# A change to a kernel

A Trainium2 kernel in raw Bass. Each change is traced through the code before it is run; then its result is given, and at the end why.

## The inputs

From the reference program:

~~~python
kernel_name = 'mk_macaron_d2_jaxref_r8_4db2c9'
~~~

The reference program's inputs, by name, type and shape:

~~~text
L0_attn_hidden_states: float32 [2, 1024, 512]
L0_attn_qkv_w: float32 [12288, 512]
L0_attn_out_w: float32 [512, 4096]
L0_attn_gate_w: float32 [4096, 512]
L0_attn_norm_w: float32 [4096]
L0_ffn_W_base: float32 [512, 512]
L0_ffn_b_base: float32 [512]
L0_ffn_W_gate: float32 [8, 512]
L0_ffn_A: float32 [8, 16, 512]
L0_ffn_B: float32 [8, 512, 16]
L1_attn_wq: float32 [512, 512]
L1_attn_bq: float32 [512]
L1_attn_wk: float32 [512, 128]
L1_attn_bk: float32 [128]
L1_attn_wv: float32 [512, 128]
L1_attn_bv: float32 [128]
L1_ffn_Wq: float32 [64, 512]
L1_ffn_Wr: float32 [48, 64]
L1_ffn_aux_keys: float32 [128, 64]
L1_ffn_aux_values: float32 [128, 512]
L1_ffn_Wvd: float32 [32, 512]
L1_ffn_Wvu: float32 [512, 32]
L1_ffn_Wu1: float32 [128, 512]
L1_ffn_bu1: float32 [128]
L1_ffn_Wu2: float32 [1, 128]
L1_ffn_bu2: float32 [1]
L1_ffn_gate_w1: float32 []
L1_ffn_gate_bias: float32 []
L1_ffn_log_rel: float32 [128]
~~~

## The kernel

This version passes the check below. Parts that the changes do not touch are left out, as marked.

~~~python
from contextlib import ExitStack
import numpy as np
import concourse.bass as bass
from concourse import mybir
# ... lines 5 to 10 stand in the diff
P = 128
D = 512
KC = D // P
NT = 16
T = NT * P
B = 2
# ... lines 17 to 22 stand in the diff
GT = T // G
CH = GT // P
BOT, RDIM, NSLOT, VB = 64, 48, 128, 32
H, KV, HD = 32, 8, 16
REP = H // KV
QK = H + KV
NSPLIT = 6
KS = NSPLIT * HD
HALF = P // 2
VW = 32
SENTINEL, TAKEN, TAKEN_LINE = -3.0e38, -3.3e38, -3.2e38
LOW = -1.0e30
GELU_SCALE = float(np.sqrt(2.0 / np.pi))
def fixed_below(value, n):
    return type(value) is int and value < n
class Chain:
    def __init__(self, eng, sem):
        self.eng, self.sem, self.n, self.base = eng, sem, 0, 0
    def beside(self, ins):
        self.n += 1
        ins.then_inc(self.sem, 1)
    def __call__(self, ins):
        self.n += 1
        ins.then_inc(self.sem, 1)
        self.eng.wait_ge(self.sem, self.base + self.n)
def apart(eng, sem):
    eng.sem_inc(sem, 1)
def looped(chains, eng, start, stop, steps, body):
    (chain,) = chains if chains else (None,)
# ... lines 52 to 61 left out
def program(nc, a, out):
    ctx = ExitStack()
    with ctx:
        def sb(name, shape, dt=F32, where=ctx):
            return where.enter_context(nc.sbuf_tensor(name, shape, dt))
        sems = {}
        def sem(name):
            if name not in sems:
                sems[name] = ctx.enter_context(nc.semaphore(name))
            return sems[name]
        psum = ctx.enter_context(nc.psum_tensor("psum", [P, 8, 512], F32))
        bank = [psum[:, i, :] for i in range(8)]
# ... lines 74 to 76 left out
        ones = sb("ones", [P, P])
# ... lines 78 to 88 left out
        x_dram = nc.dram_tensor("x_kept", [NT, P, D], F32, kind="Internal").ap()
# ... lines 90 to 143 left out
        qkb = sb("qkb", [P, 2, QK, HD], where=actx)
        rot = sb("rot", [P, 2, QK, HD], where=actx)
        rg = sb("rg", [P, 2, 2, 384], where=actx)
        pr = sb("pr", [P, 2, 2, NSLOT], where=actx)
        prt = sb("prt", [P, 2, 2, NSLOT], where=actx)
        gc = sb("gc", [P, 2, 2, P], where=actx)
        gt = sb("gt", [P, 2, 2, P], where=actx)
        gg = sb("gg", [P, 2, P], where=actx)
        actx.close()
        rec = sb("rec", [P, 4, 2, 2], where=tctx)
        qs = sb("qs", [P, 2, TB, 2, KS], BF16, where=tctx)
        ks = sb("ks", [P, TB, KS], BF16, where=tctx)
        qst = sb("qst", [P, 4, 2, TB * P], BF16, where=tctx)
        kst = sb("kst", [P, 2, TB * P], BF16, where=tctx)
        qup = sb("qup", [P, 2, 2, TB * P], BF16, where=tctx)
        kup = sb("kup", [P, 2, TB * P // 2], BF16, where=tctx)
        vst = sb("vst", [P, 2, TB, VW], where=tctx)
        pp = sb("pp", [P, 8, 512], where=tctx)
        m1 = sb("m1", [P, 2, TB], where=tctx)
        nm = sb("nm", [P, 2, 2 * TB], BF16, where=tctx)
        nmt = sb("nmt", [4 * TB, P], BF16, where=tctx)
        pvs = xb[:, 1, :]
        qr = xb[:, 0, 0:2 * TB * HD].rearrange("p (t j d) -> p t j d", t=TB, j=2)
        kr = xn[:, 0, 0:TB * HD].rearrange("p (t d) -> p t d", t=TB)
        osb = sb("osb", [P, 512], where=tctx)
        oo = sb("oo", [P, 2, 4, 2, HD], where=tctx)
        tctx.close()
        lctx = ExitStack()
        l_xn = sb("l_xn", [P, 2, D], where=lctx)
# ... lines 173 to 184 stand in the diff
        dt_tab = sb("dt_tab", [P, 2, P], where=lctx)
        kdec = sb("kdec", [P, LH], where=lctx)
        bdec = sb("bdec", [P, LH], where=lctx)
        nwh = sb("nwh", [P, LH], where=lctx)
        qT = sb("qT", [P, 2, GT], where=lctx)
        kvt = sb("kvt", [P, 2, CH, 2, P], where=lctx)
        kT = sb("kT", [P, GT], where=lctx)
        gate = sb("gate", [P, GT], where=lctx)
        qd = sb("qd", [P, GT], where=lctx)
        ktok = sb("ktok", [P, GT], where=lctx)
        sc = sb("sc", [P, GT], where=lctx)
        kvs = sb("kvs", [P, CH, P], where=lctx)
        at = sb("at", [P, GT], where=lctx)
        at2 = sb("at2", [P, GT], where=lctx)
        y1 = sb("y1", [P, GT], where=lctx)
        y_hi = sb("y_hi", [P, GT], F32R, where=lctx)
        y_lo = sb("y_lo", [P, GT], F32R, where=lctx)
        rnorm = sb("rnorm", [P, NT], where=lctx)
        lctx.close()
        PHASES = ["ffn_a", "lin", "ffn_b", "mem_a", "att", "mem_b"]
        phase_done = {p: sem(f"{p}_done") for p in PHASES}
        x_loaded, consts_loaded = sem("x_loaded"), sem("consts_loaded")
        pe_steps, act_steps = sem("pe_steps"), sem("act_steps")
        dve_steps, pool_steps = sem("dve_steps"), sem("pool_steps")
        RAISED = {}
        for what in ("bn", "xn", "xt", "xhi", "xlo"):
            RAISED[what] = {p: NT for p in PHASES}
        for what in ("ve", "sd", "norm"):
            RAISED[what] = {p: 1 for p in PHASES}
# ... lines 214 to 228 left out
        def enter(eng, phase):
            if before(phase) is not None:
# ... lines 231 to 242 left out
        def stats_dve(dve, chain, phase):
# ... lines 244 to 246 left out
            chain(dve.tensor_tensor(d[:, :], stats[:, :, 1], stats[:, :, 4], ALU.subtract))
# ... lines 248 to 252 left out
            chain(dve.reciprocal(rstd[:, :], rstd[:, :]))
# ... lines 254 to 262 left out
        def norm_dve(dve, phase, t, s, first, buf=None):
            buf = xn if buf is None else buf
            if not first:
                dve.wait_ge(sem("xt"), past(phase, "xt") + t - 1)
            dve.tensor_scalar(buf[:, s, :], x[:, t, :], rstd[:, bass.ds(t, 1)], nmr[:, bass.ds(t, 1)],
                              ALU.mult, ALU.add).then_inc(sem("xn"), 1)
        def norm_act(act, t, s):
            act.activation(xn[:, s, :], x[:, t, :], ACT.Identity, scale=rstd[:, bass.ds(t, 1)],
                           bias=nmr[:, bass.ds(t, 1)]).then_inc(sem("xn"), 1)
# ... lines 272 to 275 left out
        def transpose_pe(pe, phase, t, s, first, ps, buf=None):
            buf = xn if buf is None else buf
# ... lines 278 to 283 left out
        def hi_act(act, phase, t, s, used, ps, xh=None):
            xh = xt_hi if xh is None else xh
            act.wait_ge(sem("xt"), past(phase, "xt") + t + 1)
            if used is not None:
                act.wait_ge(sem("used"), past(phase, "used") + used)
            act.activation(xh[:, s, :, :], ps[:, :].rearrange("p (k n) -> p k n", k=KC), ACT.Copy)\
               .then_inc(sem("xhi"), 1)
        def lo_dve(dve, phase, t, s, ps, xh=None, xl=None):
            xh, xl = (xt_hi, xt_lo) if xh is None else (xh, xl)
            dve.wait_ge(sem("xhi"), past(phase, "xhi") + t + 1)
            dve.tensor_tensor(xl[:, s, :, :], ps[:, :].rearrange("p (k n) -> p k n", k=KC),
                              xh[:, s, :, :].bitcast(F32), ALU.subtract).then_inc(sem("xlo"), 1)
        def product_pe(pe, ps, s, hi, lo, c0, c1_, xh=None, xl=None, stop=True):
            xh, xl = (xt_hi, xt_lo) if xh is None else (xh, xl)
# ... lines 298 to 304 left out
        def exists(n, limit):
            return type(n) is not int or 0 <= n < limit
# ... lines 307 to 373 left out
        def ffn_act(act, phase):
            def pair(q, r):
# ... lines 376 to 379 left out
                if exists(q, NP):
# ... lines 381 to 385 left out
                    act.activation(hwt[:, :, :], FFN_H[:, 0:2 * P].rearrange("p (s n) -> p s n", s=2), ACT.Copy)\
# ... lines 387 to 395 left out
        def ffn_dve(dve, chain, phase):
            def route(q, r):
# ... lines 398 to 400 left out
                apart(dve, sem("apart_dve"))
                chain.beside(dve.max(top[:, 0, :], lg[:, 0, 0:8]))
                chain(dve.max(top[:, 1, :], lg[:, 1, 0:8]))
                dve.tensor_tensor(lgm[:, :, :], lg[:, :, 0:8], top[:, :, 0:1].to_broadcast([P, 2, 8]), ALU.subtract)\
                   .then_inc(sem("lg"), 1)
                chain(dve.tensor_copy(rep[:, :, 0:2], top[:, :, 0:2]))
                apart(dve, sem("apart_dve"))
# ... lines 408 to 413 left out
                chain(dve.tensor_reduce(rsum[:, 0, :], rw[:, :, :], AX, ALU.add))
                chain(dve.reciprocal(rsum[:, 1, :], rsum[:, 0, :]))
# ... lines 416 to 440 left out
                if exists(q, NP):
                    route(q, r)
                if exists(q - 1, NP):
                    next_stats(q - 1)
            pairs(dve, chain, 2 * 11, pair)
            dve.wait_ge(sem("x"), past(phase, "x") + NT)
            dve.sem_inc(phase_done[phase], 1)
        QQ, KK, VV, GG = range(4)
        PJ = bank[0]
        PKV = [bank[1], bank[2]]
        TS, KVP, ATP = bank[3], bank[4], bank[5]
        OUTP = [bank[6], bank[7]]
        SLOTS = LH * G
        KINDS = ["q", "k", "v", "g", "o"]
        FIRST_TILES = [0, 1, 2, 3]
        TILES_IN = {(0, QQ): [4], (0, KK): [5], (0, VV): [6, 7],
                    (1, QQ): [8, 9], (1, KK): [10, 11, 12], (1, VV): [13, 14, 15]}
        def tiles_in(k, kind):
            return TILES_IN.get((k, kind), []) if type(k) is int else []
        def c_(c):
            return slice(c * P, (c + 1) * P)
        def heads(eng, chain, steps, slot):
            def head(h, first):
                for g in range(G):
                    slot(4 * h + g, h, g, h if g >= 1 else h - 1, h if g >= 2 else h - 1,
                         not first or g >= 1, not first or g >= 2, True)
            head(0, True)
            looped([chain] if chain else [], eng, 1, LH, steps, lambda h: head(h, False))
# ... lines 469 to 478 stand in the diff
                for w, xs in ((w_hi, xa_hi), (w_hi, xa_lo), (w_lo, xa_hi)):
                    for k in range(KC):
                        last = pe.matmul(PJ[:, :], w[:, kind, k, :], xs[:, k, g * GT:(g + 1) * GT],
                                         start=(n == 0), stop=(n == 3 * KC - 1))
                        n += 1
                last.then_inc(sem(f"proj_{KINDS[kind]}"), 1)
            def project_kv(half, h, g, between=None):
                if half == 0:
                    pe.wait_ge(sem("w_lo_k"), h + 1)
                    pe.wait_ge(sem("w_lo_v"), h + 1)
                for c in (0, 1):
                    t0 = g * GT + (2 * half + c) * P
                    n = 0
                    for xs, w in ((xa_hi, w_hi), (xa_lo, w_hi), (xa_hi, w_lo)):
                        for k in range(KC):
                            last = pe.matmul(PKV[half][:, c * 256:(c + 1) * 256].rearrange("p (a n) -> p a n", a=2),
                                             xs[:, k, t0:t0 + P], w[:, KK:VV + 1, k, :],
                                             start=(n == 0), stop=(n == 3 * KC - 1))
                            n += 1
                            if between and n % 6 == 2:
                                between(2 * c + n // 6)
                last.then_inc(sem("proj_kv"), 1)
            def turned(k, kind):
                later = tiles_in(k, kind)
                return (lambda n: turn(later[n]) if n < len(later) else None) if later else None
            def slot(k, h, g, h1, h2, has1, has2, has0):
                r, r1 = g % 2, (g + 1) % 2
                m, g1 = k - 1, (g - 1) % G
                if has0:
                    if has2:
                        pe.wait_ge(sem("act_g"), k - 1)
                    if fixed_below(h, 1):
                        pe.wait_ge(sem("xlo"), past("lin", "xlo") + CH * (g + 1))
                    project(QQ, h, g)
                    for t in tiles_in(k, QQ):
                        turn(t)
                if has1:
                    pe.wait_ge(sem("act_kv"), 2 * (m + 1))
                    if has2:
                        pe.wait_ge(sem("masked"), m)
                    for c in range(CH):
                        mm = pe.transpose(TS[:, c_(c)], kvt[:, r1, c, 0, :], ident[:, :])
                    mm.then_inc(sem("tr_k"), 1)
                if has0:
                    project_kv(0, h, g, turned(k, KK))
                if has1:
                    pe.wait_ge(sem("ktok_ready"), m + 1)
                    if has2:
                        pe.wait_ge(sem("kv_ready"), m)
# ... lines 528 to 533 stand in the diff
                        mm = pe.matmul(TS[:, c_(c)], kT[:, c_(c)], qT[:, r1, c_(c)], start=True, stop=True)
                    mm.then_inc(sem("score_ps"), 1)
                if has2:
                    pe.wait_ge(sem("w_lo_o"), h2 + 1)
                    pe.wait_ge(sem("y_lo_ready"), k - 1)
                def output(c):
                    u = 4 * (k - 2) + c
                    if fixed_below(u, 2):
                        pe.wait_ge(sem("xlo"), past("lin", "xlo") + NT)
                    if not fixed_below(u, 2):
                        pe.wait_ge(sem("acc_done"), u - 1)
                    for n, (l, w) in enumerate(((y_hi, ow_hi), (y_hi, ow_lo), (y_lo, ow_hi))):
                        mm = pe.matmul(OUTP[c % 2][:, :], l[:, c_(c)], w[:, :], start=(n == 0), stop=(n == 2))
                    mm.then_inc(sem("out_ps"), 1)
                if has0:
                    project_kv(1, h, g, output if has2 else turned(k, VV))
                elif has2:
                    for c in range(CH):
                        output(c)
                if has1:
                    if has0:
                        pe.wait_ge(sem("act_q"), k + 1)
                    else:
                        pe.wait_ge(sem("act_g"), k - 1)
                    project(GG, h1, g1)
                    pe.wait_ge(sem("masked"), m + 1)
                    pe.wait_ge(sem("qd_ready"), m + 1)
                    pe.wait_ge(sem("kv_ready"), m + 1)
                    if has2:
                        pe.wait_ge(sem("at_ready"), m)
                    for c in range(CH):
                        state = (c - 1) % CH if c or g1 % 2 else None
                        pe.matmul(ATP[:, c_(c)], kvt[:, r1, c, 1, :], sc[:, c_(c)], start=True, stop=state is None)
                        if state is not None:
                            mm = pe.matmul(ATP[:, c_(c)], kvs[:, state, :], qd[:, c_(c)], start=False, stop=True)
                    mm.then_inc(sem("at_ps"), 1)
            heads(pe, None, 0, slot)
            pe.wait_ge(sem("sq_done"), SLOTS)
            pe.wait_ge(sem("act_g"), SLOTS)
            for t in range(NT):
                mm = pe.matmul(bank[0][:, 2 * t:2 * t + 2], sq[:, t * P:(t + 1) * P], ones[:, 0:2],
                               start=True, stop=True)
            mm.then_inc(sem("ss_ps"), 1)
        def lin_act(act):
            stats_act(act, "lin")
# ... lines 579 to 585 stand in the diff
                if h is not None:
                    over, times = {4: ("out_ps", 4 * G), KK: ("proj_kv", 2 * G), VV: ("proj_kv", 2 * G)}.get(
                        kind, (f"proj_{KINDS[kind]}", G))
                    act.wait_ge(sem(over), times * (h + 1))
                if kind == 4:
# ... lines 591 to 598 stand in the diff
            def slot(k, h, g, h1, h2, has1, has2, has0):
                r, r1 = g % 2, (g + 1) % 2
                m = k - 1
                more = has0 and not (type(h) is int and h == LH)
                if has0:
                    for t in tiles_in(k, QQ):
                        hi(t)
                    act.wait_ge(sem("proj_q"), k + 1)
# ... lines 607 to 613 stand in the diff
                    act.wait_ge(sem("tr_k"), m + 1)
                    if has2:
                        act.wait_ge(sem("score_ps"), m)
                    act.activation(kT[:, :], TS[:, :], ACT.Copy).then_inc(sem("kT_ready"), 1)
                if has0:
                    for half, kind in ((0, KK), (1, VV)):
                        for t in tiles_in(k, kind):
# ... lines 621 to 627 stand in the diff
                        whi(VV, h + 1, h)
                if has1:
# ... lines 630 to 636 stand in the diff
                    if has2:
                        act.wait_ge(sem("sq_done"), m)
                    act.activation(at[:, :], ATP[:, :], ACT.Copy).then_inc(sem("at_ready"), 1)
                    if has2:
                        act.wait_ge(sem("out_ps"), 4 * m)
                        if g == 1 and has0:
                            whi(4, h, h - 1)
                    act.wait_ge(sem("y1_ready"), m + 1)
                    act.activation(y_hi[:, :], y1[:, :], ACT.Copy, scale=nwh[:, bass.ds(h1, 1)])\
                       .then_inc(sem("y_hi_ready"), 1)
            heads(act, None, 0, slot)
            act.wait_ge(sem("ss_ve"), 1)
# ... lines 649 to 665 stand in the diff
                r1 = (g + 1) % 2
                m, g1 = k - 1, (g - 1) % G
                for t in tiles_in(k, QQ) + tiles_in(k, KK):
                    normalise(t)
                if has1:
                    dve.wait_ge(sem("act_kv"), 2 * (m + 1))
                    if has2:
                        dve.wait_ge(sem("kv_ps"), m)
                        dve.wait_ge(sem("at_ps"), m)
                    dve.tensor_scalar(ktok[:, :].rearrange("p (c n) -> p c n", c=CH), kvt[:, r1, :, 0, :],
                                      kdec[:, bass.ds(h1, 1)], None, ALU.mult).then_inc(sem("ktok_ready"), 1)
                    dve.wait_ge(sem("tab_loaded"), 16 * (h1 + 1))
                    dve.wait_ge(sem("act_q"), m + 1)
                    dve.tensor_tensor(qd[:, :].rearrange("p (c n) -> p c n", c=CH),
                                      qT[:, r1, :].rearrange("p (c n) -> p c n", c=CH),
                                      dt_tab[:, 1, :].unsqueeze(1).to_broadcast([P, CH, P]), ALU.mult)\
                       .then_inc(sem("qd_ready"), 1)
                    dve.wait_ge(sem("kv_ps"), m + 1)
                    for c in range(CH - g1 % 2):
                        if g1 % 2 == 0 and c == 0:
                            chain(dve.tensor_copy(kvs[:, 0, :], KVP[:, c_(0)]))
                        else:
                            chain(dve.scalar_tensor_tensor(kvs[:, c, :], kvs[:, (c - 1) % CH, :],
                                                           bdec[:, bass.ds(h1, 1)], KVP[:, c_(c)],
                                                           ALU.mult, ALU.add))
                    dve.sem_inc(sem("kv_ready"), 1)
                    dve.wait_ge(sem("score_ps"), m + 1)
                    dve.tensor_tensor(sc[:, :].rearrange("p (c n) -> p c n", c=CH),
# ... lines 694 to 699 stand in the diff
                    if fixed_below(k, 3):
                        dve.wait_ge(sem("acc_zero"), 1)
                    for c in range(CH):
                        u = 4 * (k - 2) + c
                        tt = ((g - 2) % G) * CH + c
# ... lines 705 to 711 stand in the diff
                        dve.wait_ge(sem("y_hi_ready"), m)
                    dve.scalar_tensor_tensor(y1[:, :], gate[:, :], 1.0, at[:, :], ALU.add, ALU.mult)\
                       .then_inc(sem("y1_ready"), 1)
                    dve.wait_ge(sem("y_hi_ready"), m + 1)
# ... lines 716 to 722 stand in the diff
                              1.0 / (LH * P), EPS, ALU.mult, ALU.add).then_inc(sem("ss_ve"), 1)
            dve.wait_ge(sem("ss_sd"), 1)
            chain(dve.reciprocal(rnorm[:, :], rnorm[:, :]))
            for n in range(XL):
                dve.wait_ge(sem(f"x_back{n}"), 16)
            with dve.Fori(0, G) as g:
                for c in range(CH):
                    t = CH * g + c
                    dve.scalar_tensor_tensor(x[:, t, :], x[:, t, :], rnorm[:, bass.ds(t, 1)], x_in[:, t, :],
                                             ALU.mult, ALU.add).then_inc(sem("lin_x"), 1)
                for c in range(CH):
                    dve.wait_ge(sem("lin_x"), CH * g + (c + 1))
                    bn_dve(dve, "ffn_b", CH * g + c)
# ... lines 736 to 752 stand in the diff
                if fixed_below(k, 3) and has2:
# ... lines 754 to 767 stand in the diff
                    chain(pool.tensor_tensor(part, part, at2[:, :], ALU.add))
                    pool.wait_ge(sem("y1_ready"), m + 1)
                    pool.sem_inc(sem("sq_done"), 1)
            heads(pool, chain, 8, slot)
        def lin_sync(sp):
            sp.dma_start(kdec[:, :], a["kdec"]).then_inc(sem("lin_consts"), 16)
            sp.dma_start(bdec[:, :], a["bdec"]).then_inc(sem("lin_consts"), 16)
            sp.dma_start(nwh[:, :], a["norm_w"]).then_inc(sem("lin_consts"), 16)
            sp.dma_start(w_raw[:, :, :, :], a["w_heads"][0]).then_inc(sem("w_loaded"), 16)
            sp.dma_start(ow_raw[:, :], a["ow_heads"][0]).then_inc(sem("ow_loaded"), 16)
            sp.dma_start(dt_tab[:, :, :], a["decay"][0]).then_inc(sem("tab_loaded"), 16)
            sp.dma_start(x_dram.rearrange("t p n -> p t n"), x[:, :, :]).then_inc(sem("x_kept"), 16)
            def head(n):
                sp.wait_ge(sem("w_lo_g"), n)
                sp.dma_start(w_raw[:, :, :, :], a["w_heads"][n]).then_inc(sem("w_loaded"), 16)
                sp.wait_ge(sem("w_lo_o"), n)
                sp.dma_start(ow_raw[:, :], a["ow_heads"][n]).then_inc(sem("ow_loaded"), 16)
                sp.wait_ge(sem("masked"), 4 * n)
                sp.wait_ge(sem("qd_ready"), 4 * n)
                sp.dma_start(dt_tab[:, :, :], a["decay"][n])\
                  .then_inc(sem("tab_loaded"), 16)
            with sp.Fori(1, LH) as n:
                head(n)
            sp.wait_ge(sem("w_lo_g"), LH)
            sp.dma_start(w_raw[:, :, :, :], a["w_heads"][0]).then_inc(sem("w_loaded"), 16)
            sp.wait_ge(sem("proj_g"), SLOTS)
            for n in range(XL):
                w = NT // XL
                sp.dma_start(x_in[:, n * w:(n + 1) * w, :],
# ... lines 797 to 825 left out
        def mem_prep_act(act):
            act.wait_ge(sem("mp_rk"), 1)
            act.activation(small[0:RDIM, P:2 * P], bank[0][0:RDIM, 0:NSLOT], ACT.Copy).then_inc(sem("mp_rk_sb"), 1)
            act.wait_ge(sem("mp_v2"), 1)
            act.activation(v2t[0:VB, :], bank[1][0:VB, 0:NSLOT], ACT.Copy).then_inc(sem("mp_v2_sb"), 1)
            act.wait_ge(sem("mp_m"), 1)
            act.activation(small2[0:BOT, 0:P], bank[2][0:BOT, 0:NSLOT], ACT.Copy).then_inc(sem("mp_m_sb"), 1)
            act.wait_ge(sem("mp_v3"), 1)
            act.activation(v3[:, :], bank[3][:, :], ACT.Copy).then_inc(sem("mp_v3_sb"), 1)
            for k in range(KC):
                act.wait_ge(sem("mp_w"), k + 1)
                act.activation(kc(W1F)[:, k, 0:P], bank[4 + k][:, 0:P], ACT.Copy, scale=float(1 / np.sqrt(RDIM)))\
                   .then_inc(act_steps, 1)
                act.activation(kc(W1F)[:, k, P:2 * P], bank[4 + k][:, P:2 * P], ACT.Copy, scale=float(1 / np.sqrt(BOT)))\
                   .then_inc(act_steps, 1)
            act.wait_ge(act_steps, 2 * KC)
            for n, (raw, hi, _) in enumerate(MEM_SPLITS):
                act.activation(hi, raw, ACT.Copy).then_inc(sem("mem_hi"), 1)
        def split_att_act(act):
            act.wait_ge(sem("att_loaded"), ATT_LOADED)
            for raw, hi, _ in ATT_SPLITS:
                act.activation(hi, raw, ACT.Copy).then_inc(sem("att_hi"), 1)
        def split_lo_pool(pool, splits, name):
            for n, (raw, hi, lo) in enumerate(splits):
                pool.wait_ge(sem(f"{name}_hi"), n + 1)
                pool.tensor_tensor(lo, raw, hi.bitcast(F32), ALU.subtract).then_inc(sem(f"{name}_lo"), 1)
        MEM_A = [psum[:, 2:4, :], psum[:, 4:6, :]]
        MEM_Y = [bank[6], bank[7]]
        def mem_pe(pe, phase):
            pe.wait_ge(sem("ls"), past(phase, "ls") + 1)
            pe.matmul(MEM_Y[0][:, 0:2], ones[:, :], lsum[:, 0:2], start=True, stop=True).then_inc(sem("lm"), 1)
# ... lines 857 to 884 left out
        def mem_act(act, phase):
            act.wait_ge(sem("vh"), past(phase, "vh") + 1)
            act.activation(lv[:, :], lv[:, :], ACT.Ln, bias=1.0, accum_out=lsum[:, 0:1]).then_inc(sem("lv"), 1)
            def pair(q, r):
                if exists(q - 1, NP):
# ... lines 890 to 892 left out
                    act.activation(prt[:, 1 - r, :, :], MEM_A[1 - r][:, :, 384:512], ACT.Copy).then_inc(sem("prt"), 1)
# ... lines 894 to 898 left out
                if exists(q - 1, NP):
                    act.wait_ge(sem("learned"), past(phase, "learned") + q)
                    act.activation(th1[:, 1 - r, :], lrn[:, 1 - r, :], ACT.Tanh, scale=0.5).then_inc(sem("t1"), 1)
                    for s in (0, 1):
# ... lines 903 to 905 left out
                        act.activation(xb[:, s, :], x[:, t, :], ACT.Identity, scale=hr[:, bass.ds(t, 1)],
                                       bias=hn[:, bass.ds(t, 1)]).then_inc(sem("xb"), 1)
                    act.wait_ge(sem("u"), past(phase, "u") + q)
                    act.activation(th2[:, 1 - r, :], uu[:, 1 - r, :], ACT.Tanh, scale=0.5).then_inc(sem("t2"), 1)
                if exists(q, NP):
                    act.wait_ge(sem("cubic"), past(phase, "cubic") + q + 1)
                    act.activation(gt[:, r, :, :], gc[:, r, :, :], ACT.Tanh, scale=GELU_SCALE).then_inc(sem("gt"), 1)
# ... lines 913 to 921 left out
        def mem_pool(pool, chain, phase):
            def cubic(q, r):
# ... lines 924 to 928 left out
                apart(pool, sem("apart_pool"))
# ... lines 930 to 940 left out
            def gate_in(q, r):
                pool.wait_ge(sem("t1"), past(phase, "t1") + q + 1)
                apart(pool, sem("apart_pool"))
                chain(pool.tensor_scalar(gu_in[:, :], th1[:, r, :], 1.25, 1.25, ALU.mult, ALU.add))
                chain(pool.tensor_tensor(gu_in[:, :], gu_in[:, :], nv[:, bass.ds(2 * q, 2)], ALU.add))
                for s1, s2, op0, op1 in ((0.0, 5.0, ALU.max, ALU.min), (-0.5, 1.0 / 1.5, ALU.add, ALU.mult),
                                         (0.0, 1.0, ALU.max, ALU.min)):
                    apart(pool, sem("apart_pool"))
                    chain(pool.tensor_scalar(gu_in[:, :], gu_in[:, :], s1, s2, op0, op1))
                apart(pool, sem("apart_pool"))
# ... lines 951 to 960 left out
        def mem_dve(dve, chain, phase):
# ... lines 962 to 967 left out
            dve.sem_inc(sem("ls"), 1)
            dve.wait_ge(sem("lm"), past(phase, "lm") + 1)
            chain(dve.tensor_scalar(mean1[:, 0:1], MEM_Y[0][:, 0:1], 1.0 / T, 1e-6, ALU.mult, ALU.add))
            chain(dve.reciprocal(mean1[:, 1:2], mean1[:, 0:1]))
            dve.tensor_scalar(nv[:, :], lv[:, :], mean1[:, 1:2], 0.5, ALU.mult, ALU.mult).then_inc(sem("nv"), 1)
            dve.wait_ge(sem("nv"), past(phase, "nv") + 1)
            def learned(q, r):
                dve.wait_ge(sem("gelu"), past(phase, "gelu") + q + 1)
                chain(dve.tensor_reduce(gm[:, 0, :], gg[:, :, :], AX, ALU.add))
                dve.tensor_scalar(lrn[:, r, :], gm[:, 0, :], sc3[:, 0:1], None, ALU.add).then_inc(sem("learned"), 1)
            def route(q, r):
# ... lines 979 to 985 left out
                apart(dve, sem("apart_dve"))
                for s, done in ((0, chain.beside), (1, chain)):
                    done(dve.max(mtop[:, s, :], rg[:, r, s, 0:P]))
                apart(dve, sem("apart_dve"))
# ... lines 990 to 995 left out
                dve.tensor_reduce(nmx[:, r, :], am, AX, ALU.max, negate=True).then_inc(sem("am"), 1)
            def add(q, r):
# ... lines 998 to 1000 left out
                chain(dve.reciprocal(gm[:, 3, :], psm[:, r, :]))
# ... lines 1002 to 1024 left out
            dve.sem_inc(phase_done[phase], 1)
# ... lines 1026 to 1050 left out
        def qkv_pool(pool):
            def tile(t, s, first, last, pos):
# ... lines 1053 to 1056 left out
                for half in (0, 1):
                    lo_, hi_ = half * (HD // 2), (1 - half) * (HD // 2)
# ... lines 1059 to 1070 left out
        def qkv_dve(dve, chain):
# ... lines 1072 to 1112 left out
            dve.sem_inc(sem("att_qkv"), 1)
# ... lines 1114 to 1135 left out
        def att_pe(pe):
# ... lines 1137 to 1173 left out
            def maxima(kv, d):
# ... lines 1175 to 1182 left out
                apart(pe, sem("apart_pe"))
# ... lines 1184 to 1214 left out
            def step(kv, st):
                if (e := at_step(st, -15, 16)) is not None:
# ... lines 1217 to 1221 left out
                for i in range(4):
                    if i == 2:
                        for j, offset in ((0, -14), (1, -10)):
                            if (dq := at_step(st, offset, TB)) is not None:
# ... lines 1226 to 1236 left out
                if (d := at_step(st, 11, TB)) is not None:
                    turn_out(kv, d)
                if (d := at_step(st, -3, TB)) is not None:
                    maxima(kv, d)
            walk(None, pe, 0, step)
        def att_act(act):
            act.wait_ge(sem("att_qkv"), 1)
            def keys(kv, e):
# ... lines 1245 to 1250 left out
                act.activation(kst[0:KS, e % 2, :], TRB[0:KS, :], ACT.Copy).then_inc(sem("stack_sb"), 1)
            def queries(kv, d, j):
# ... lines 1253 to 1258 left out
                act.activation(qst[0:KS, d % 4, j, :], TRB[0:KS, :], ACT.Copy).then_inc(sem("stack_sb"), 1)
            def step(kv, st):
                g, e = SPAN * kv + st, at_step(st, -15, 16)
                if exists(g, SPAN * KV):
                    for i in range(4):
# ... lines 1264 to 1266 left out
                        act.activation(pp[:, 4 * (st % 2) + i, :], ST[i % 2][:, :], ACT.Exp, scale=0.25)\
                           .then_inc(sem("probs"), 1)
                        if i == 0 and e is not None:
                            keys(kv, e)
                elif e is not None:
                    keys(kv, e)
                for j, offset in ((0, -14), (1, -10)):
                    if (d := at_step(st, offset, TB)) is not None:
                        queries(kv, d, j)
                d = at_step(st, 8, TB)
                if d is not None and exists(4 * kv + d, UNITS):
# ... lines 1278 to 1280 left out
                    act.activation(pvs[:, :], PV[:, :], ACT.Copy).then_inc(sem("pv_sb"), 1)
                d = at_step(st, 11, TB)
                if d is not None and exists(4 * kv + d, UNITS):
# ... lines 1284 to 1287 left out
                    act.activation(osb[:, :], TR[:, :], ACT.Copy).then_inc(sem("out_read"), 1)
                d = at_step(st, -3, TB)
                if d is not None and exists(4 * kv + d, UNITS):
# ... lines 1291 to 1294 left out
                    act.activation(nmt[:, :], TRB[0:2 * PAIR * TB, 0:P], ACT.Copy).then_inc(sem("nmt_ready"), 1)
            walk(None, act, 0, step)
        def att_dve(dve, chain):
            def step(kv, st):
                d, pos = (st + 12) // TB, (st + 12) % TB
                u = 4 * kv + d
                if exists(u, UNITS):
                    if pos == 0 and not fixed_below(u, 1):
                        dve.wait_ge(sem("nm_ready"), u)
                    for i in range(2 * pos, 2 * pos + 2):
                        dve.wait_ge(sem("score2"), 16 * u + (i + 1))
                        dve.tensor_reduce(m1[:, i // TB, i % TB:i % TB + 1], SB[i % 2].rearrange("p h n -> p (h n)"),
                                          AX, ALU.max).then_inc(sem("max_read"), 1)
                if pos == TB - 1 and exists(u, UNITS):
# ... lines 1309 to 1313 left out
                    dve.scalar_tensor_tensor(nm[:, 1, :], flat_m, -1.0, nm[:, 0, :], ALU.mult, ALU.subtract)\
                       .then_inc(sem("nm_ready"), 1)
                d = at_step(st, 12, TB)
                if d is not None and exists(4 * kv + d, UNITS):
# ... lines 1318 to 1321 left out
                    dve.reciprocal(rec[:, :, :, :].rearrange("p i j h -> p i (j h)"),
# ... lines 1323 to 1332 left out
            dve.sem_inc(phase_done["att"], 1)
        def att_pool(pool, chain):
            pool.wait_ge(sem("att_qkv"), 1)
            def stack(src, res, row, order):
                (h0, *hs), (m0, *ms), (l0,) = order
                apart(pool, sem("apart_pool"))
                chain(pool.tensor_copy(row(h0), src))
                chain(pool.tensor_tensor(res, src, row(h0), ALU.subtract))
                apart(pool, sem("apart_pool"))
                chain(pool.tensor_copy(row(m0), res))
                chain(pool.tensor_tensor(row(l0), res, row(m0), ALU.subtract))
                for i, first in [(i, h0) for i in hs] + [(i, m0) for i in ms]:
                    apart(pool, sem("apart_pool"))
                    chain(pool.tensor_copy(row(i), row(first)))
            def add(kv, d):
# ... lines 1348 to 1356 left out
                view = x[:, b * TB:(b + 1) * TB, bass.ds((kv + d // 4) * (REP * HD) + d % 2 * (PAIR * HD), PAIR * HD)]
                pool.tensor_tensor(view, view, oo[:, :, :, :, :].rearrange("p h i j d -> p (h i) (j d)"), ALU.add)\
                    .then_inc(sem("out_added"), 1)
            def queries(kv, e, pair):
# ... lines 1361 to 1363 left out
                stack(qk[:, t0:t0 + TB, bass.ds(kv * REP + PAIR * pair, PAIR), :], qr,
                      lambda i: qs[:, pair, :, :, i * HD:(i + 1) * HD], ((0, 2, 5), (1, 3), (4,)))
                pool.sem_inc(sem("q_stacked"), 1)
            def slot(kv, e):
# ... lines 1368 to 1370 left out
                stack(qk[:, t0:t0 + TB, bass.ds(H + kv, 1), :].rearrange("p t h d -> p t (h d)"), kr,
                      lambda i: ks[:, :, i * HD:(i + 1) * HD], ((0, 1, 4), (2, 3), (5,)))
                pool.sem_inc(sem("k_stacked"), 1)
# ... lines 1374 to 1378 left out
                apart(pool, sem("apart_pool"))
                chain(pool.tensor_copy(vst[:, e, :, 0:HD], vv[:, t0:t0 + TB, bass.ds(kv, 1), :]
                                       .rearrange("p t h d -> p t (h d)")))
                pool.sem_inc(sem("v_ready"), 1)
                add(kv, 2 * e - 3)
            def head(kv):
                slot(kv, 0)
                slot(kv, 1)
# ... lines 1387 to 1390 left out
        def att_sync(sp):
            def keys_up(kv, e):
                n = 2 * kv + e
                sp.wait_ge(sem("stack_sb"), TURNS * n + 1)
                if not fixed_below(n, 2):
                    apart(sp, sem("apart_sp"))
                    sp.wait_ge(sem("score2"), 32 * (n - 1))
                apart(sp, sem("apart_sp"))
                sp.dma_start(kup[HALF:P, e, :], kst[0:HALF, e, 512:1024]).then_inc(sem("k_up"), 16)
            def queries_up(kv, d, j):
                u = 4 * kv + d
                sp.wait_ge(sem("stack_sb"), stacks_done(kv, d, j))
                if not fixed_below(u, 2):
                    apart(sp, sem("apart_sp"))
                    sp.wait_ge(sem("score2"), 16 * (u - 1))
                apart(sp, sem("apart_sp"))
                sp.dma_start(qup[HALF:P, d % 2, j, :], qst[0:HALF, d, j, :]).then_inc(sem("q_up"), 16)
            def maxima(kv, d):
# ... lines 1409 to 1412 left out
                apart(sp, sem("apart_sp"))
# ... lines 1414 to 1449 left out
        def _(act):
# ... lines 1451 to 1454 left out
            for raw, hi, _ in FFN_SPLITS:
                act.activation(hi, raw, ACT.Copy).then_inc(sem("ffn_hi"), 1)
            act.wait_ge(consts_loaded, 16)
            act.activation(identb[:, :], ident[:, :], ACT.Copy).then_inc(sem("identb_ready"), 1)
# ... lines 1459 to 1500 left out
        def _(dve):
            chain = Chain(dve, dve_steps)
            chain(dve.memset(ones[:, :], 1.0))
# ... lines 1504 to 1510 left out
            dve.sem_inc(sem("hb_ready"), 1)
# ... lines 1512 to 1547 left out
def decay_tables():
    f = np.float32
    slope = ((1.0 / 2.0 ** (8.0 / LH)) ** (np.arange(LH) + 1.0) * (1.0 - 1 / (32 - 1 + 1e-05) + 1e-05)).astype(f)
# ... lines 1551 to 1556 left out
    both = np.stack([diag, np.broadcast_to(q[:, None, :], diag.shape)], axis=2)
    block = np.broadcast_to(np.exp(-slope * P).T, (P, LH))
    return both.astype(f), np.ascontiguousarray(k.T).astype(f), np.ascontiguousarray(block).astype(f)
# ... lines 1560 to 1564 left out
    both = np.stack([np.concatenate([c, c], 1), np.concatenate([-s, s], 1)], axis=1)
# ... lines 1566 to 1570 left out
def kernel(**inputs):
# ... lines 1572 to 1577 left out
    arr["x"] = i["L0_attn_hidden_states"].reshape(T, D)
    arr["ident"] = np.eye(P, dtype=f)
    arr["b_base"] = rows(i["L0_ffn_b_base"])
    arr["w_base_t"] = chunked(i["L0_ffn_W_base"].T)
    a_t = i["L0_ffn_A"].reshape(E * R, D).T
    arr["w_ag_t"] = chunked(np.concatenate([a_t, i["L0_ffn_W_gate"].T, np.zeros((D, 256 - P - E), f)], axis=1))
    arr["lora_b_t"] = i["L0_ffn_B"].transpose(0, 2, 1).reshape(E * R, D)
    qkv = i["L0_attn_qkv_w"].reshape(LH, 3, P, KC, P)
    gw = i["L0_attn_gate_w"].reshape(LH, 1, P, KC, P)
    arr["w_heads"] = np.concatenate([qkv, gw], axis=1).transpose(0, 4, 1, 3, 2)
    arr["ow_heads"] = i["L0_attn_out_w"].T.reshape(LH, P, D)
    arr["norm_w"] = i["L0_attn_norm_w"].reshape(LH, P).T
# ... lines 1590 to 1595 left out
    arr["wr_t"] = i["L1_ffn_Wr"].T
    arr["keys_t"] = i["L1_ffn_aux_keys"].T
    arr["values_t"] = chunked(i["L1_ffn_aux_values"].T).reshape(P, KC * NSLOT)
    arr["wvd_t"] = chunked(i["L1_ffn_Wvd"].T).reshape(P, KC * VB)
    arr["wvu_t"] = i["L1_ffn_Wvu"].T
    arr["wu1_t"] = chunked(i["L1_ffn_Wu1"].T)
# ... lines 1602 to 1607 left out
    aps = {n: nc.dram_tensor(f"in_{n}", v.shape, F32, kind="ExternalInput").ap() for n, v in arr.items()}
    out = nc.dram_tensor("out_x", (T, D), F32, kind="ExternalOutput").ap()
    program(nc, aps, out)
    r = _run(nc, [{f"in_{n}": v for n, v in arr.items()}], core_ids=[0])
    return np.asarray(r.results[0]["out_x"]).reshape(B, T // B, D)
~~~

## The check

Each version is built for the chip and then run in the instruction-level simulator with its race detector on. The run must end, and the outputs must be finite and agree with the reference within bounds. A version can fail by a data race, a semaphore race, a deadlock, NaN or inf, wrong values, a read of memory that it has not written, or a refusal by the build. The simulator fills memory that was never written with NaN and refuses most reads of bytes that still belong to an earlier tile. The race detector takes semaphore waits and drains, with what follows from them, as order. Queue order serves between TensorE's matmuls and transposes, except in the row-tile case below; on another engine it does not order a compute instruction's write after an earlier compute instruction's read, whatever the distance. It also counts as data races, when nothing orders them, two engines on one PSUM bank and 32-partition quadrant, reads included; two matmuls from different row tiles of one tiling mode into one bank and quadrant; and two Pool instructions in which different Q7 cores both read or both write the same 16 partitions, the cores being counted from each operand's start partition. A wait on an engine's compute instruction covers its earlier compute instructions. Most reads of SBUF or PSUM bytes last written under another tensor's name are refused, padding included.

## Change 1, to the kernel above

~~~diff
--- before.py
+++ after.py
@@ -5,6 +5,7 @@
 F32 = mybir.dt.float32
 F32R = mybir.dt.float32r
 BF16 = mybir.dt.bfloat16
+F16 = mybir.dt.float16
 ALU = mybir.AluOpType
 ACT = mybir.ActivationFunctionType
 AX = mybir.AxisListType.X
@@ -17,6 +18,7 @@
 XL = 4
 TB = NT // B
 EPS = 1e-5
+X_UP, W_TOP, W_LEAST = 1024.0, 2.0 ** 15, 1e-30
 E, R = 8, 16
 LH = 32
 G = 4
@@ -173,12 +175,17 @@
         back = ExitStack()
         x_in = sb("x_in", [P, NT, D], where=back)
         back.close()
-        xa_hi = sb("xa_hi", [P, KC, T], F32R, where=lctx)
-        xa_lo = sb("xa_lo", [P, KC, T], F32R, where=lctx)
+        xa_hi = sb("xa_hi", [P, KC, T], F16, where=lctx)
+        xa_lo = sb("xa_lo", [P, KC, T], F16, where=lctx)
         sq = sb("sq", [P, T], where=lctx)
         w_raw = sb("w_raw", [P, 4, KC, P], where=lctx)
-        w_hi = sb("w_hi", [P, 4, KC, P], F32R, where=lctx)
-        w_lo = sb("w_lo", [P, 4, KC, P], F32R, where=lctx)
+        w_hi = sb("w_hi", [P, 4, KC, P], F16, where=lctx)
+        w_lo = sb("w_lo", [P, 4, KC, P], F16, where=lctx)
+        w_max = sb("w_max", [P, 2], where=lctx)
+        w_sum = sb("w_sum", [P, 2], where=lctx)
+        w_up = sb("w_up", [P, 1], where=lctx)
+        w_down = sb("w_down", [P, LH + 1], where=lctx)
+        w_half = sb("w_half", [P, LH + 1], where=lctx)
         ow_raw = sb("ow_raw", [P, D], where=lctx)
         ow_hi = sb("ow_hi", [P, D], F32R, where=lctx)
         ow_lo = sb("ow_lo", [P, D], F32R, where=lctx)
@@ -469,10 +476,15 @@
             slot(SLOTS, LH, 0, LH - 1, LH - 1, True, True, False)
             slot(SLOTS + 1, LH, 1, LH, LH - 1, False, True, False)
         def lin_pe(pe):
+            def bound(n):
+                pe.wait_ge(sem("w_max"), n + 1)
+                pe.matmul(KVP[:, 3 * P:3 * P + 2], ones[:, :], w_max[:, :], start=True, stop=True)\
+                  .then_inc(sem("w_bound"), 1)
             def turn(t):
                 transpose_pe(pe, "lin", t, t % 2, t < 2, OUTP[t % 2], l_xn)
             for t in FIRST_TILES:
                 turn(t)
+            bound(0)
             def project(kind, h, g):
                 pe.wait_ge(sem(f"w_lo_{KINDS[kind]}"), h + 1)
                 n = 0
@@ -528,6 +540,8 @@
                     for c in range(CH - g1 % 2):
                         mm = pe.matmul(KVP[:, c_(c)], ktok[:, c_(c)], kvt[:, r1, c, 1, :], start=True, stop=True)
                     mm.then_inc(sem("kv_ps"), 1)
+                    if has0 and g == 2:
+                        bound(h + 1)
                     pe.wait_ge(sem("kT_ready"), m + 1)
                     pe.wait_ge(sem("act_q"), m + 1)
                     for c in range(CH):
@@ -579,7 +593,8 @@
             def hi(t):
                 act.wait_ge(sem("xt"), past("lin", "xt") + t + 1)
                 act.activation(xa_hi[:, :, t * P:(t + 1) * P],
-                               OUTP[t % 2].rearrange("p (k n) -> p k n", k=KC), ACT.Copy).then_inc(sem("xhi"), 1)
+                               OUTP[t % 2].rearrange("p (k n) -> p k n", k=KC), ACT.Copy, scale=X_UP)\
+                   .then_inc(sem("xhi"), 1)
             for t in FIRST_TILES:
                 hi(t)
             def whi(kind, n, h):
@@ -591,8 +606,8 @@
                     act.wait_ge(sem("ow_loaded"), 16 * (n + 1))
                     act.activation(ow_hi[:, :], ow_raw[:, :], ACT.Copy).then_inc(sem("w_hi_o"), 1)
                 else:
-                    act.wait_ge(sem("w_loaded"), 16 * (n + 1))
-                    act.activation(w_hi[:, kind, :, :], w_raw[:, kind, :, :], ACT.Copy)\
+                    act.wait_ge(sem("w_scale"), n + 1)
+                    act.activation(w_hi[:, kind, :, :], w_raw[:, kind, :, :], ACT.Copy, scale=w_up[:, 0:1])\
                        .then_inc(sem(f"w_hi_{KINDS[kind]}"), 1)
             for kind in range(5):
                 whi(kind, 0, None)
@@ -607,7 +622,9 @@
                     if has2:
                         act.wait_ge(sem("at_ps"), k - 1)
                         act.wait_ge(sem("qd_ready"), k - 1)
-                    act.activation(qT[:, r, :], PJ[:, :], ACT.Silu).then_inc(sem("act_q"), 1)
+                    if g == 0 and not (type(h) is int and h == LH):
+                        act.wait_ge(sem("w_unscale"), h + 1)
+                    act.activation(qT[:, r, :], PJ[:, :], ACT.Silu, scale=w_down[:, bass.ds(h, 1)]).then_inc(sem("act_q"), 1)
                     if g == 3:
                         whi(QQ, h + 1, h)
                 if has1:
@@ -621,7 +638,8 @@
                             hi(t)
                         act.wait_ge(sem("proj_kv"), 2 * k + (half + 1))
                         act.activation(kvt[:, r, 2 * half:2 * half + 2, :, :],
-                                       PKV[half].rearrange("p (c a n) -> p c a n", c=2, a=2), ACT.Silu)\
+                                       PKV[half].rearrange("p (c a n) -> p c a n", c=2, a=2), ACT.Silu,
+                                       scale=w_down[:, bass.ds(h, 1)])\
                            .then_inc(sem("act_kv"), 1)
                     if g == 3:
                         whi(KK, h + 1, h)
@@ -630,7 +648,8 @@
                     act.wait_ge(sem("proj_g"), m + 1)
                     if has2:
                         act.wait_ge(sem("y1_ready"), m)
-                    act.activation(gate[:, :], PJ[:, :], ACT.Tanh, scale=0.5).then_inc(sem("act_g"), 1)
+                    act.activation(gate[:, :], PJ[:, :], ACT.Tanh, scale=w_half[:, bass.ds(h1, 1)])\
+                       .then_inc(sem("act_g"), 1)
                     if g == 0 and has0:
                         whi(GG, h, h - 1)
                     act.wait_ge(sem("at_ps"), m + 1)
@@ -649,17 +668,44 @@
             act.activation(rnorm[:, :], rnorm[:, :], ACT.Sqrt).then_inc(sem("ss_sd"), 1)
         def lin_dve(dve, chain):
             stats_dve(dve, chain, "lin")
+            def biggest(n):
+                dve.wait_ge(sem("w_loaded"), 16 * (n + 1))
+                dve.tensor_reduce(w_max[:, :], w_raw[:, :, :, :].rearrange("p (a j) k n -> p a (j k n)", a=2), AX,
+                                  ALU.max, apply_absolute_value=True).then_inc(sem("w_max"), 1)
+            def scale(n):
+                dve.wait_ge(sem("w_bound"), n + 1)
+                chain(dve.tensor_copy(w_sum[:, :], KVP[:, 3 * P:3 * P + 2]))
+                apart(dve, sem("apart_dve"))
+                chain(dve.tensor_tensor(w_sum[:, 0:1], w_sum[:, 0:1], w_sum[:, 1:2], ALU.add))
+                chain(dve.tensor_scalar(w_sum[:, 0:1], w_sum[:, 0:1], 1.0 / W_TOP, W_LEAST, ALU.mult, ALU.max))
+                dve.reciprocal(w_up[:, 0:1], w_sum[:, 0:1]).then_inc(sem("w_scale"), 1)
+                chain(dve.tensor_scalar(w_down[:, bass.ds(n, 1)], w_sum[:, 0:1], 1.0 / X_UP, None, ALU.mult))
+                chain(dve.tensor_scalar(w_half[:, bass.ds(n, 1)], w_sum[:, 0:1], 0.5 / X_UP, None, ALU.mult))
+                dve.sem_inc(sem("w_unscale"), 1)
             def normalise(t):
                 dve.wait_ge(sem("xhi"), past("lin", "xhi") + t + 1)
-                dve.tensor_tensor(xa_lo[:, :, t * P:(t + 1) * P], OUTP[t % 2].rearrange("p (k n) -> p k n", k=KC),
-                                  xa_hi[:, :, t * P:(t + 1) * P].bitcast(F32), ALU.subtract)\
+                dve.scalar_tensor_tensor(xa_lo[:, :, t * P:(t + 1) * P],
+                                         OUTP[t % 2].rearrange("p (k n) -> p k n", k=KC), X_UP,
+                                         xa_hi[:, :, t * P:(t + 1) * P], ALU.mult, ALU.subtract)\
                    .then_inc(sem("xlo"), 1)
                 if t + 2 < NT:
                     norm_dve(dve, "lin", t + 2, t % 2, False, l_xn)
             for t in (0, 1):
                 norm_dve(dve, "lin", t, t, True, l_xn)
-            for t in FIRST_TILES:
+            def low(kind, n):
+                dve.wait_ge(sem(f"w_hi_{KINDS[kind]}"), n + 1)
+                dve.scalar_tensor_tensor(w_lo[:, kind, :, :], w_raw[:, kind, :, :], w_up[:, 0:1],
+                                         w_hi[:, kind, :, :], ALU.mult, ALU.subtract)\
+                   .then_inc(sem(f"w_lo_{KINDS[kind]}"), 1)
+            biggest(0)
+            for t in FIRST_TILES[:2]:
                 normalise(t)
+            scale(0)
+            low(QQ, 0)
+            for t in FIRST_TILES[2:]:
+                normalise(t)
+            for kind in (KK, VV, GG):
+                low(kind, 0)
             dve.wait_ge(sem("lin_consts"), 48)
             chain(dve.tensor_scalar(nwh[:, :], nwh[:, :], 0.5, None, ALU.mult))
             def slot(k, h, g, h1, h2, has1, has2, has0):
@@ -694,6 +740,10 @@
                                       TS[:, :].rearrange("p (c n) -> p c n", c=CH),
                                       dt_tab[:, 0, :].unsqueeze(1).to_broadcast([P, CH, P]), ALU.mult)\
                        .then_inc(sem("masked"), 1)
+                    if has0 and g == 1:
+                        biggest(h + 1)
+                    if has0 and g == 2:
+                        scale(h + 1)
                 for t in tiles_in(k, VV):
                     normalise(t)
                 if has2:
@@ -705,7 +755,11 @@
                         dve.wait_ge(sem("out_ps"), u + 1)
                         dve.tensor_tensor(x[:, tt, :], OUTP[c % 2][:, :], x[:, tt, :], ALU.add)\
                            .then_inc(sem("acc_done"), 1)
+                if has0 and g == 3:
+                    low(QQ, h + 1)
                 if has1:
+                    if g == 0 and has0 and has2:
+                        low(GG, h)
                     dve.wait_ge(sem("act_g"), m + 1)
                     dve.wait_ge(sem("at_ready"), m + 1)
                     if has2:
@@ -716,7 +770,10 @@
                     dve.scalar_tensor_tensor(y_lo[:, :], y1[:, :], nwh[:, bass.ds(h1, 1)],
                                              y_hi[:, :].bitcast(F32), ALU.mult, ALU.subtract)\
                        .then_inc(sem("y_lo_ready"), 1)
-            heads(dve, chain, 14, slot)
+                if has0 and g == 3:
+                    low(KK, h + 1)
+                    low(VV, h + 1)
+            heads(dve, chain, 14 + 5, slot)
             dve.wait_ge(sem("acc_done"), 4 * SLOTS)
             dve.wait_ge(sem("ss_ps"), 1)
             dve.tensor_scalar(rnorm[:, :], bank[0][:, 0:2 * NT].rearrange("p (t c) -> p t c", c=2)[:, :, 0],
@@ -736,17 +793,11 @@
             dve.wait_ge(sem("lin_x"), NT)
             dve.sem_inc(phase_done["lin"], 1)
         def lin_pool(pool, chain):
-            def wlo(kind, n):
-                pool.wait_ge(sem(f"w_hi_{KINDS[kind]}"), n + 1)
-                if kind == 4:
-                    pool.tensor_tensor(ow_lo[:, :], ow_raw[:, :], ow_hi[:, :].bitcast(F32), ALU.subtract)\
-                        .then_inc(sem("w_lo_o"), 1)
-                else:
-                    pool.tensor_tensor(w_lo[:, kind, :, :], w_raw[:, kind, :, :],
-                                       w_hi[:, kind, :, :].bitcast(F32), ALU.subtract)\
-                        .then_inc(sem(f"w_lo_{KINDS[kind]}"), 1)
-            for kind in range(5):
-                wlo(kind, 0)
+            def wlo(n):
+                pool.wait_ge(sem("w_hi_o"), n + 1)
+                pool.tensor_tensor(ow_lo[:, :], ow_raw[:, :], ow_hi[:, :].bitcast(F32), ALU.subtract)\
+                    .then_inc(sem("w_lo_o"), 1)
+            wlo(0)
             chain(pool.memset(sq[:, :], 0.0))
             def slot(k, h, g, h1, h2, has1, has2, has0):
                 m, g1 = k - 1, (g - 1) % G
@@ -754,14 +805,9 @@
                     pool.wait_ge(sem("x_kept"), 16)
                     pool.wait_ge(sem("xn"), past("lin", "xn") + NT)
                     pool.memset(x[:, :, :], 0.0).then_inc(sem("acc_zero"), 1)
-                if has0 and g == 3:
-                    for kind in (QQ, KK, VV):
-                        wlo(kind, h + 1)
                 if has1:
-                    if g == 0 and has0:
-                        wlo(GG, h)
                     if g == 1 and has0 and has2:
-                        wlo(4, h)
+                        wlo(h)
                     pool.wait_ge(sem("at_ready"), m + 1)
                     chain(pool.tensor_tensor(at2[:, :], at[:, :], at[:, :], ALU.mult))
                     part = sq[:, g1 * GT:(g1 + 1) * GT]
~~~

### Trace

1. The hunks, in order.
- Constants: `F16`; `X_UP` = 1024, `W_TOP` = 2^15, `W_LEAST`.
- SBUF: `xa_hi`, `xa_lo`, `w_hi`, `w_lo` go from F32R to F16. New tiles are `w_max`, `w_sum`, `w_up`, `w_down`, `w_half`.
- PE: new `bound(n)`, a matmul into `KVP[:, 3 * P:3 * P + 2]` (bank 4) with semaphores `w_max` and `w_bound`. It is called once in the prologue and at `g == 2` right after `kv_ps`.
- ACT: `hi` scales by `X_UP`. `whi` waits `w_scale` and scales by `w_up`. The Silu and Tanh activations take `w_down` and `w_half`, with a wait on `w_unscale`.
- DVE: `biggest`, `scale`, `low`; a changed `normalise`; a reordered prologue; calls in slots g = 0 to 3; steps 14 + 5.
- Pool: `wlo` keeps only the `ow` split.

2. Sizes. T = 2048, G = 4, so GT = 512 and CH = 4. F16 halves `xa_hi`, `xa_lo`, `w_hi` and `w_lo`, and the new tiles are at most 33 fp32 words per partition, so space shrinks. `w_down` has LH + 1 = 33 columns. The last `scale(h + 1)` writes column 32, inside the tile.

3. Operand legality. The projections have both operands in F16 and write fp32 PSUM. `bound` has `ones` and `w_max`, both fp32. `low` writes F16 to SBUF, not PSUM, and takes `w_up[:, 0:1]` as an fp32 pointer scalar. `normalise` has one PSUM tensor and one SBUF tensor, which respects the limit of one PSUM input for VectorE. The reduce writes fp32 `w_max`. No refusal is found in the printed lines.

4. Does the prologue deadlock? DVE issues `norm_dve` 0 and 1, then `biggest(0)` (waits `w_loaded` 16), then `normalise(0)` and `normalise(1)`, which also produce xn 2 and 3. PE can then turn tiles 2 and 3 and run `bound(0)`, whose wait `w_max` >= 1 is met. `scale(0)` waits `w_bound` 1 and raises `w_scale`. ACT passes its four `hi` calls, which need only xt, and reaches `whi(QQ, 0)`. `low(QQ, 0)` then gets `w_hi_q`. It closes: no cycle.

5. Initial writes. `w_up` is written by the reciprocal before `w_scale`. `w_down` column 0 is written before `w_unscale` 1, and ACT waits `w_unscale` >= h + 1 at g = 0. `w_half` is written before that same increment. Every new tile has its writer first.

6. Reload of `w_raw`. `head(1)` of `lin_sync` waits `w_lo_g` >= 1, raised by `low(GG, 0)`. `biggest(1)` at k = 1 waits `w_loaded` >= 32. For h = 31, `biggest(32)` needs 16 * 33, supplied by the extra load after `sp.wait_ge(sem("w_lo_g"), LH)`. `low(GG, 31)` comes at g = 0 of head 31, before `biggest(32)` at g = 1. No hang here.

7. Reuse of `w_up` and `w_lo`. `scale(h + 1)` rewrites `w_up` at g = 2. Its last readers are `whi(GG, h)` on ACT and `low(GG, h)` on DVE at g = 0. DVE waited `w_hi_g` for the former, and chained DVE steps have come in between. `low(QQ, h + 1)` waits `w_hi_q`, which ACT raises after `proj_q` reached 4(h + 1), so PE has finished with the old QQ weights. `low(KK)` and `low(VV)` wait on `w_hi_k` and `w_hi_v`, gated by `proj_kv` in the same way. These are ordered.

8. Does `bound` overwrite live columns of KVP? At g = 2, g1 = 1, so `for c in range(CH - g1 % 2)` runs c = 0, 1, 2 and touches columns 0 to 383. `bound` writes columns 384 and 385. The bytes are disjoint from this slot's products. Its `start=True` clears written bits over the whole bank, but each kv product is a finished single matmul, so no sum is lost.

9. Disjoint columns do not settle the bank. The Trainium skill's PSUM page says two engines on one bank and quadrant collide even at different addresses, and the check counts that as a data race. Take k = 2 (h = 0, g = 2, m = 1). PE issues three matmuls into KVP, `mm.then_inc(sem("kv_ps"), 1)` makes `kv_ps` 2, and then `bound(1)` runs `pe.wait_ge(sem("w_max"), n + 1)`, that is `w_max` >= 2, and the matmul into bank 4.

10. Which line makes DVE finish with KVP before that matmul? In slot k = 2 DVE runs `dve.wait_ge(sem("kv_ps"), m + 1)`, then three chained `scalar_tensor_tensor` operations reading `KVP[:, c_(c)]` over all 128 partitions, then `dve.sem_inc(sem("kv_ready"), 1)`. `w_max` = 2 was raised by `biggest(1)` at the end of slot k = 1, before DVE enters slot 2. So `bound(1)`'s wait says nothing about slot 2's reads. PE's earlier `kv_ready` wait is for m, the previous slot; the wait for `kv_ready` m + 1 stands later, after `project(GG, h1, g1)`.

11. Does the opposite order hold, DVE reading only after `bound`? The DVE wait before the reads is on `kv_ps`, attached to the matmul before `bound`; a wait covers earlier instructions, not later ones. DVE's waits on `score_ps` and `w_bound`, which do follow `bound`, come after the reads. Neither direction is ordered. In time, both streams are released by the same kv matmuls, so PE writes bank 4 about when DVE begins reading it.

12. Does it recur? Every head has a slot with g = 2 and has0 true, so the pair arises at k = 2, 6, 10 and on, whatever the schedule. The prologue `bound(0)` is free of it: no slot has yet read KVP, and `scale(0)` reads after `w_bound`.

13. The other side of bank 4: `scale(h + 1)` copies KVP after `w_bound`, and the copy is chained. PE's next kv matmuls wait `ktok_ready` m + 2, which DVE issues after that copy. Ordered. `w_max` is next rewritten by `biggest` after `scale` waited on `w_bound`, so the matmul's read of it is done.

14. Numerics. `ones` sums the row maxima, and adding the two halves bounds every weight. Scaled weights stay near or below 2^15, under fp16's maximum, and the inverse scale with 1/1024 is applied in each activation. The hi/lo pairs keep the precision close to the old split. No value fault appears ahead of the race.

15. Forecast: the unordered access to PSUM bank 4 between the `bound(h + 1)` matmul and DVE's KVP reads, first at k = 2, is reported as a data race. It is certain on every schedule, and no earlier build or hang fault was found.

Verdict before the run: it fails with a data race (chance of passing: 5 in 100).

### Result

The version failed with a data race.

~~~text
PsumBankConflict: PSUM bank conflict (core 0): DVE READ(psum) and the earlier PE WRITE(psum) both use PSUM bank 4, partitions 0-31, and nothing orders them: the earlier instruction is PE instruction #740 and engine DVE is only synchronized with PE instructions through #739.
Prior Instruction I-13320 :  PE Matmult wait:S[w_max]>=2 out=[dt.float32@psum_set+2432:[[4096, 128], [1, 2]]] in=[dt.float32@w_max_set:[[2, 128], [1, 2]], dt.float32@ones_set:[[128, 128], [1, 128]]] start_tensor_calc=True stop_tensor_calc=True tile_size=(128, 128) tile_position=(0, 0)  update:S[w_bound]++1
Current Instruction I-8037 : DVE TensorScalarPtr wait:S[kv_ps]>=2 out=[dt.float32@kvs_set:[[512, 128], [1, 128]]] in=[dt.float32@kvs_set+384:[[512, 128], [1, 128]], dt.float32@bdec_set:[[32, 128], [1, 1]], dt.float32@psum_set+2048:[[4096, 128], [1, 128]]] op0=AluOpType.mult reverse0=False op1=AluOpType.add reverse1=False apply_transpose=False is_tensor_scalar_addr=False is_scalar_tensor_tensor=True is_tensor_tensor_scan=False negate_second_output=False  update:S[dve_steps]++1
~~~

## Trying a fix

Steps 9 to 11 found it: PE #740, the matmul of `bound(1)` that waits `w_max` >= 2, writes bank 4, while DVE's wait `kv_ps` >= 2 covers PE only through #739. `bound` has to follow `kv_ready` >= m + 1, but precede the outputs, whose `acc_done` comes after `scale`.

~~~diff
--- before.py
+++ after.py
@@ -541,6 +541,4 @@
                         mm = pe.matmul(KVP[:, c_(c)], ktok[:, c_(c)], kvt[:, r1, c, 1, :], start=True, stop=True)
                     mm.then_inc(sem("kv_ps"), 1)
-                    if has0 and g == 2:
-                        bound(h + 1)
                     pe.wait_ge(sem("kT_ready"), m + 1)
                     pe.wait_ge(sem("act_q"), m + 1)
@@ -548,4 +546,7 @@
                         mm = pe.matmul(TS[:, c_(c)], kT[:, c_(c)], qT[:, r1, c_(c)], start=True, stop=True)
                     mm.then_inc(sem("score_ps"), 1)
+                    if has0 and g == 2:
+                        pe.wait_ge(sem("kv_ready"), m + 1)
+                        bound(h + 1)
                 if has2:
                     pe.wait_ge(sem("w_lo_o"), h2 + 1)
~~~

The three chained `scalar_tensor_tensor` reads of KVP in the slot come before `kv_ready` m + 1, so the bound matmul now follows them. DVE reaches that increment from `kv_ps` m + 1 without needing `score_ps`, `w_bound` or an output of this slot, so the new wait closes no cycle. `scale` still gets `w_bound` before the accumulations that PE's outputs need. No tile or chained count changes. The residual risk is a second fault in left-out lines or in the fp16 arithmetic. Chance of passing: 87 in 100.

The patched version passed the check.

The run confirms that with this order in place no race or deadlock is left and the values are within bounds; the patched version was not run on a chip. The patch cures the fault. "`bound` has to follow `kv_ready` >= m + 1" is too strong: placed before the kv matmuls, behind `kv_ready` m, it would be covered by `kv_ps`. "Precede the outputs" is too strong as well: only `output(2)` and `output(3)` wait for an `acc_done` that DVE raises in this slot after `scale`. Given up at g = 2 is the overlap of DVE's KVP work with PE's `project_kv(1, ...)`.

## Why change 1 failed

The rule stands in the Trainium skill's PSUM page and in the stated check: two engines on one bank and quadrant need an order, whatever the address.

Before the change, PE wrote KVP with the kv matmuls alone. The last of them raised `kv_ps`, and the next slot's waited for `kv_ready`, so each side was held back for the other.

A chip can be harmed: the page reports `PSUM_COLLISION` and mostly wrong data for colliding readers. Chip behaviour of this kernel is not run.

The trace in hindsight. Steps 9 to 11 decided it.

Step 10 is false in placing `biggest(1)` "at the end of slot k = 1". It follows `masked` in mid-slot, before `normalise` of tiles 13 to 15 and the y1 work. It still precedes slot 2, so the finding stands. Step 7 puts `whi(GG, h)` and `low(GG, h)` at g = 0; for head 0 both are in the prologue, which leaves its order intact.

The pass of the patched version settles, for the simulator, the doubts on operand legality, prologue progress and fp16 values in steps 3, 4 and 14. It also ran step 13's order, with `scale(h + 1)` still after `masked`. No second fault showed.

To carry over. When a matmul is added into spare columns of a PSUM bank that another engine reads or writes, check each access of that engine to the bank: either the matmul is ordered after it, or the access comes behind a wait that covers the matmul, directly or through another engine. Disjoint columns give no protection within one bank and quadrant.
